# A third PSUM bank pair for the key transposes, and bank-by-bank matmul order in the first and last chunk of each stretch

A Trainium2 kernel in raw Bass, reviewed for correctness before it was run.

## The reference

~~~python
import numpy as np
import jax
import jax.numpy as jnp
def _softmax(x, axis=-1):
    return jax.nn.softmax(x, axis=axis)
def _gelu(x):
    return jax.nn.gelu(x, approximate=True)
def _silu(x):
    return jax.nn.silu(x)
def _sigmoid(x):
    return jax.nn.sigmoid(x)
def _layernorm(x, axis=-1, eps=1e-05):
    m = jnp.mean(x, axis=axis, keepdims=True)
    v = jnp.var(x, axis=axis, keepdims=True)
    return (x - m) / jnp.sqrt(v + eps)
def _scatter_add(tgt, idx, src, axis=0):
    return tgt.at[idx].add(src)
def _segment_sum(src, seg, n):
    return jax.ops.segment_sum(src, seg, n)
kernel_name = 'mk_gnn_preln_d1_gnn_r8_b86b4c'
def setup_inputs(seed: int=0):
    np.random.seed(seed)
    _w = jnp.asarray
    def _rec_inputs():
        import jax
        import jax.numpy as jnp
        _gk = jax.random.key(seed)
        x = -0.000202 + 1 * jax.random.normal(jax.random.fold_in(_gk, 1), (12500, 64), jnp.float32)
        src = jax.random.randint(jax.random.fold_in(_gk, 2), (400000,), 0, 12500, jnp.int32)
        dst = jax.random.randint(jax.random.fold_in(_gk, 3), (400000,), 0, 12500, jnp.int32)
        _o = jnp.argsort(dst, stable=True)
        src = src[_o]
        dst = dst[_o]
        return (x, src, dst)
    x, src, dst = _rec_inputs()
    def _L0_gnn_setup():
        import jax, jax.numpy as jnp
        import numpy as np
        N = 12500
        E = 150000
        D = 64
        L = 3
        key = jax.random.key(seed)
        ks = jax.random.split(key, 8)
        s = 1.0 / np.float32(np.sqrt(D))
        x = jax.random.normal(ks[0], (N, D), jnp.float32)
        edge_index = jax.random.randint(ks[1], (2, E), 0, N, dtype=jnp.int32)
        W1 = jax.random.normal(ks[2], (L, D, D), jnp.float32) * s
        b1 = jnp.zeros((L, D), jnp.float32)
        W2 = jax.random.normal(ks[3], (L, D, D), jnp.float32) * s
        b2 = jnp.zeros((L, D), jnp.float32)
        Wf = jax.random.normal(ks[4], (D, D), jnp.float32) * s
        bf = jnp.zeros((D,), jnp.float32)
        return {'x': x, 'edge_index': edge_index, 'W1': W1, 'b1': b1, 'W2': W2, 'b2': b2, 'Wf': Wf, 'bf': bf}
    _L0_gnn_all = _L0_gnn_setup()
    _L0_gnn_in = {k: v for k, v in _L0_gnn_all.items() if k in ('W1', 'b1', 'W2', 'b2', 'Wf', 'bf')}
    del _L0_gnn_all
    return {'x': x, 'src': src, 'dst': dst, 'L0_gnn_W1': _L0_gnn_in['W1'], 'L0_gnn_b1': _L0_gnn_in['b1'], 'L0_gnn_W2': _L0_gnn_in['W2'], 'L0_gnn_b2': _L0_gnn_in['b2'], 'L0_gnn_Wf': _L0_gnn_in['Wf'], 'L0_gnn_bf': _L0_gnn_in['bf']}
def reference(x, src, dst, L0_gnn_W1, L0_gnn_b1, L0_gnn_W2, L0_gnn_b2, L0_gnn_Wf, L0_gnn_bf):
    import jax
    import jax.numpy as jnp
    def _L0_gnn_ref(x, edge_index, W1, b1, W2, b2, Wf, bf):
        import jax, jax.numpy as jnp
        import numpy as np
        N = 12500
        E = 150000
        D = 64
        L = 3
        row, col = (edge_index[0], edge_index[1])
        h = x
        for l in range(L):
            def mlp(z):
                return jnp.maximum(z @ W1[l] + b1[l], 0.0) @ W2[l] + b2[l]
            msgs = mlp(h[col])
            agg = jax.ops.segment_sum(msgs, row, num_segments=N)
            h = mlp(h + agg)
        return h @ Wf + bf
    edge_index = jnp.stack([src, dst])
    h = jnp.maximum(_layernorm(x, axis=-1), 0.0)
    x = x + _L0_gnn_ref(h, edge_index, L0_gnn_W1, L0_gnn_b1, L0_gnn_W2, L0_gnn_b2, L0_gnn_Wf, L0_gnn_bf)
    return x
_drawn_inputs = setup_inputs
def setup_inputs(seed=0):
    import zlib
    import numpy as np
    out = dict(_drawn_inputs(seed))
    spreads = {'L0_gnn_b1': (0.0, 0.1), 'L0_gnn_b2': (0.0, 0.1), 'L0_gnn_bf': (0.0, 2.0)}
    factors = {'x': 119.276}
    for name, (base, spread) in spreads.items():
        noise = np.random.default_rng([zlib.crc32(name.encode()), seed]).standard_normal(out[name].shape)
        drawn = base * np.exp(spread * noise) if base else spread * noise
        out[name] = jnp.asarray(drawn.astype(out[name].dtype))
    for name, factor in factors.items():
        out[name] = (out[name] * factor).astype(out[name].dtype)
    return out
~~~

## The kernel before

This version passed the check below.

Parts that the change does not touch are left out, as marked.

~~~python
from contextlib import ExitStack
import numpy as np
import concourse.bass as bass
from concourse import mybir
from concourse.alu_op_type import AluOpType as ALU
F32, F16, F8 = mybir.dt.float32, mybir.dt.float16, mybir.dt.float8e4
I32, U16, U8 = mybir.dt.int32, mybir.dt.uint16, mybir.dt.uint8
ACT = mybir.ActivationFunctionType
AX = mybir.AxisListType
ds = bass.ds
P = 128
N, D, L, E = 12500, 64, 3, 400000
KT = -(-N // P)
NP = KT * P
TAIL = N - (KT - 1) * P
GN = 4
HALF = NP // 2
HALF_T = KT // 2
HI = P // GN
LO = HALF // HI
TG = P // GN
MAIN, OVER = 128, 64
WIN = MAIN + OVER
GRAN = 16
ROWS = E // GRAN
FAN = 128
TOP = -(-ROWS // FAN)
LAST_START = ROWS - WIN // GRAN
WT = -(-KT * TG // P)
KG = 5
PAIRS = TG // 2
TRIO = 3
WAVE = 4
MAINS = 2 * WAVE
WKEYS = WAVE * TRIO
BATCH = 2
KINDS = 3
KEYS = KINDS * PAIRS * TRIO
NIBBLE = 16
COUNT_UNIT = 2.0 ** -9
LO_BITS = 9
PK = 100
PC = E // PK
ROUND = 12582912.0
BIG = 1 << 24
HOTS = 4
PSLOTS = 3
BUILD = KT // 2
TB = PAIRS // BATCH
IB = 2 * TB
TW = PAIRS // WAVE
IW = 2 * TW
WB = WAVE // BATCH
KEEP_LAG = 2
WITH = LO + 2
NB = 448
SBB = 4
SBC = NB * SBB
SBH = SBC // 2
SBT = SBC // P
SB = NP // SBC
CK = 7
CH = KT // CK
RING = 4
WIDE = 2
SLOT_LOADS = [len(range(s, CH, RING)) for s in range(RING)]
ORDER = [c for c in range(CH) if c % SB < SB - 1] + [SB - 1, CH - 1]
EARLY = CH - 2
EARLY_PEAKS = 2 * (SB - 1)
SCALED = 2.0 ** 10
SCALED_LIMIT = 2.0 ** 15
EPS = 1e-5
LN_SUM_TO_MEAN = 1.0 / D
def gnn_kernel(nc, x, src, dst, W1, b1, W2, b2, Wf, bf, out):
    ctx = ExitStack()
    with ctx:
        def sb(name, shape, dt):
            return ctx.enter_context(nc.sbuf_tensor(name, shape, dt))
        def sem(name):
            return ctx.enter_context(nc.semaphore(name))
        def scratch(name, shape, dt):
            return nc.dram_tensor(name, shape, dt, kind="Internal").ap()
# ... lines 83 to 104 left out
        ones16 = sb("ones16", [P, 2], F16)
        iota = sb("iota", [P, LO], F16)
        node_i = sb("node_i", [P, WT], I32)
        node = sb("node", [P, WT], F32)
# ... lines 109 to 120 left out
        ARENA = 95232
        arena = sb("arena", [P, ARENA], U8)
        def view(at, shape, dt, rows=P):
            size = {F32: 4, I32: 4, F16: 2, U8: 1}[dt]
            n = size * int(np.prod(shape))
            assert at % 4 == 0 and at + n <= ARENA
            v = arena[0:rows, at:at + n].bitcast(dt)
            if len(shape) == 2:
# ... lines 129 to 139 left out
        first_f, at = view(at, [TOP], F32, 1)
        keys, at = view(0, [KINDS, 4 * WT, KEYS // KINDS], F16)
        win, end = view(at, [WT, WIN], I32)
        win_row, end = view(end, [KG, WIN], I32)
# ... lines 144 to 146 left out
        compare_fan = hT[:, WT * FAN:2 * WT * FAN].rearrange("p (t f) -> p t f", f=FAN)
        col_key, end = view(ARENA - 2 * KINDS * WT * 2 * P, [WT, 2 * P], F16)
        row_key, end = view(end, [WT, 2 * P], F16)
        weight, end = view(end, [WT, 2 * P], F16)
        assert end <= ARENA
        hot_c, at = view(at, [HOTS, WKEYS, WITH], F16)
        hot_r, at = view(at, [HOTS, WKEYS, P], F16)
        stage, at = view(at, [2 * TG, LO], U8)
        key_now = sb("key_now", [P, 2, KEYS, 2], F16)
        over_weight = sb("over_weight", [P, 2, TW, WAVE], F32)
        hS = sb("hS", [D, 2 * P], F32)
        uS = sb("uS", [D, 2 * P], F32)
        row_edges, _ = view(ARENA - 2 * BUILD * IB * 2 * BATCH, [BUILD * IB, 2 * BATCH], F16)
        ring, at = view(0, [RING, CK * SBH], U8)
        spread, at = view(at, [WIDE, 2, CK * SBH], U8)
        zP, at = view(at, [SBC], F32)
        U, at = view(at, [SBC], F32, D)
# ... lines 164 to 188 left out
        ps = ctx.enter_context(nc.psum_tensor("ps", [P, 8, 512], F32))
        s = {n: sem(n) for n in (
# ... lines 191 to 194 left out
            "quotients_made", "x_centred", "squares_made", "columns_found", "columns_kept",
            "keys_made", "keys_turned", "mains_kept", "overs_kept", "keys_copied", "overs_copied", "rows_made", "hots_made", "overs_weighted", "inverses_made", "batch_multiplied", "batch_kept",
            "counts_stored_0", "counts_stored_1",
            "h_copied", "hidden0_done", "hidden0_kept", "message0_done", "message_kept",
            "peak_found", "peak_made", "peak_shared", "scale_made", "upper_made", "parts_made",
            "counts_unpacked", "counts_used", "sums_done", "sums_read", "u_done", "u_kept", "h_done", "h_kept", "h_saved",
            "v_done", "v_kept", "m_done", "m_kept", "x_again", "out_done", "out_made", "out_read", "out_stored",
            "good_made", "good_shared", "verdict",
        )}
        gs = {n: sem("general_" + n) for n in (
            "tensor", "scalar", "vector", "loaded", "stored", "zeros_made", "agg_cleared", "below_made")}
        es = [{n: sem(f"edges_{n}_{l}") for n in (
            "dst_loaded", "src_loaded", "messages", "sums", "vector", "tensor", "added")} for l in range(L)]
        windows_gathered = [sem(f"windows_gathered_{n}") for n in range(WT // KG)]
        counts_loaded = [sem(f"counts_loaded_{r}") for r in range(RING)]
        counts_stored = [s["counts_stored_0"], s["counts_stored_1"]]
        chain = [0]
        def link(ins, eng):
            chain[0] += 1
            ins.then_inc(s["vector_chain"], 1)
            eng.wait_ge(s["vector_chain"], chain[0])
        passed = {e: sem(f"waits_passed_{e}") for e in ("sync", "scalar", "tensor", "gpsimd")}
        def wait_alone(eng, semaphore, value):
            eng.wait_ge(semaphore, value)
            if not isinstance(value, int):
                eng.sem_inc(passed[{"SP": "sync", "Activation": "scalar", "PE": "tensor", "Pool": "gpsimd"}[eng.engine.name]], 1)
        TILE_SIGNALS = {"tensor": [3] + [6] * (L - 1) + [4], "scalar": [2] + [4] * (L - 1) + [3],
                        "vector": [2] + [3] * (L - 1) + [3], "loaded": [16] + [32] * (L - 1) + [48],
                        "stored": [16] + [32] * (L - 1) + [16]}
        EDGE_CHUNKS = E // P
        def tiles_before(kind, l, t):
            each = TILE_SIGNALS[kind]
            return t * each[l + 1] + KT * sum(each[:l + 1])
        def general(eng, tile, edges):
            eng.wait_ge(s["verdict"], 1)
            fine = eng.value_load(good_i[0:1, 0:1], min_val=0, max_val=1)
            with eng.If(fine < 1):
                for l in range(-1, L):
                    if tile is not None:
                        with eng.Fori(0, KT - 1) as i:
                            tile(l, i)
                        tile(l, KT - 1)
                    if edges is not None and l < L - 1:
                        edges(l + 1)
        def key_bank(n):
            banks = ps[:, 4 + 2 * (n % 2):6 + 2 * (n % 2), :].rearrange("p two n -> p (two n)").bitcast(F16).rearrange(
                "p (two n) -> p two n", two=2)
            return banks[:, :, 0:KINDS * P].rearrange("p two (j g) -> p two j g", g=P)
        def key_rows(n):
            return keys[:, :, 4 * n:4 * n + 4, :].rearrange("p j k (b c) -> p j (k b) c", c=WKEYS)
        block = ctx.enter_context(nc.Block())
        @block.sync
        def _(sp):
            sp.dma_start(dst_t, dst.rearrange("(p c) -> p c", p=PK)).then_inc(s["dst_loaded"], 16)
            sp.dma_start(src_t, src.rearrange("(p c) -> p c", p=PK)).then_inc(s["src_loaded"], 16)
            weights = [(W1s[0:D], W1.rearrange("l k m -> k l m")), (W1s[D:P], W1.rearrange("l k m -> k l m")),
                       (W2s[:], W2.rearrange("l k m -> k l m")), (Wfs[:], Wf), (b1s[:], b1.rearrange("l d -> d l")),
                       (b2s[:], b2.rearrange("l d -> d l")),
                       (b2row[:], b2.rearrange("l d -> (l d)").partition_broadcast(P)), (bfrow[:], bf.partition_broadcast(P))]
            for to, frm in weights:
                if to.ndim == 3 and to.shape[0] == P and frm.ndim == 2:
                    to = to.rearrange("p l d -> p (l d)")
                with nc.allow_non_contiguous_dma(reason="192 biases"):
                    sp.dma_start(to, frm).then_inc(s["weights_loaded"], 16)
            sp.wait_ge(s["firsts_made"], 1)
            sp.wait_ge(s["pad_made"], 1)
            sp.dma_start(firsts_dram[0:ROWS].rearrange("(p c) -> p c", p=PK), firsts).then_inc(s["firsts_stored"], 16)
            sp.dma_start(firsts_dram[ROWS:].rearrange("(p c) -> p c", p=1), pad_i[:]).then_inc(s["firsts_stored"], 16)
            sp.wait_ge(s["firsts_stored"], 32)
            with nc.allow_non_contiguous_dma(reason="one number of each row"):
                sp.dma_start(first_i, firsts_dram.rearrange("(p r f) -> p r f", p=1, f=FAN)[:, :, 0]).then_inc(
                    s["tops_loaded"], 16)
            sp.wait_ge(s["packed_made"], 1)
            sp.dma_start(packed_dram.rearrange("(p c) -> p c", p=PK), pc).then_inc(s["packed_stored"], 16)
            sp.wait_ge(s["h0_made"], 1)
            sp.dma_start(h0_dram.rearrange("(k p) d -> p k d", p=P), msg[:]).then_inc(s["h0_stored"], 16)
            with sp.Fori(0, BUILD) as i:
                for u in range(2):
                    wait_alone(sp, s["batch_kept"], i * IB + (u + 1) * TB)
                    sp.dma_start(counts_dram[ds(i * 2 + u, 1)].rearrange("k g p n -> p (k g) n"),
                                 stage[:, u * TG:(u + 1) * TG, :]).then_inc(counts_stored[u], 16)
            sp.wait_ge(counts_stored[0], 16 * BUILD)
# ... lines 277 to 279 left out
            def load_stretch(sbase, l, first):
                g = sbase + l * SB
                for c in range(CH):
                    r = c % RING
                    if c >= RING:
                        wait_alone(sp, s["counts_unpacked"], g * CH + (c - RING + 1))
                    elif not first:
                        before = max(k for k in range(CH) if k % RING == r)
                        wait_alone(sp, s["counts_unpacked"], g * CH + (before + 1 - CH))
                    sp.dma_start(ring[:, r, :].rearrange("p (k n) -> p k n", k=CK),
                                 counts_rows[ORDER[c]][:, :, ds(sbase * SBH, SBH)]).then_inc(counts_loaded[r], 16)
            def load_x(sbase):
                for w in range(2):
                    sp.dma_start(x_t[:, 7 * w:7 * w + 7, :],
                                 x[ds((sbase - 1) * SBH + w * HALF, SBH), :].rearrange("(k p) d -> p k d", p=P)).then_inc(
                        s["x_again"], 16)
            for l in range(L):
                load_stretch(0, l, l == 0)
                with sp.Fori(1, SB) as i:
# ... lines 299 to 301 left out
                    if l == L - 1:
                        wait_alone(sp, s["out_made"], 2 * i)
                        for w in range(2):
                            sp.dma_start(out[ds((i - 1) * SBH + w * HALF, SBH), :].rearrange("(k p) d -> p k d", p=P),
                                         out_t[:, 7 * w:7 * w + 7, :]).then_inc(s["out_stored"], 16)
            sp.wait_ge(s["out_made"], 2 * (SB - 1))
            last = (SB - 1) * SBH
            pieces = [(slice(0, 7), last, P), (slice(7, SBT - 1), last + HALF, P), (slice(SBT - 1, SBT), (KT - 1) * P, TAIL)]
            for t, at, n in pieces:
                rows = (t.stop - t.start - 1) * P + n
# ... lines 312 to 320 left out
            def tile(l, i):
                rows = ds(i * P, P)
                n = TAIL if isinstance(i, int) else P
                sp.dma_start(tile_h, (h0_dram if l <= 0 else h_dram)[rows, :]).then_inc(gs["loaded"], 16)
                if l >= 0:
# ... lines 326 to 349 left out
        def _(pool):
# ... lines 351 to 383 left out
            pool.wait_ge(s["h0_kept"], -(-KT // 4))
            pool.wait_ge(s["mains_kept"], WT)
            pool.wait_ge(s["overs_kept"], WT)
            def copy_keys(i, u, first):
                if not first:
# ... lines 389 to 423 left out
            def save_h(l, i):
                pool.wait_ge(s["h_kept"], (i + l * SB) * SBB + SBB)
                for w in range(2):
                    nc.gpsimd.tensor_copy(hT[0:D, ds(i * SBH + w * HALF, SBH)], hN[:, w * SBH:(w + 1) * SBH]).then_inc(
                        s["h_saved"], 1)
            share_peak(0)
# ... lines 430 to 453 left out
        def _(dve):
# ... lines 455 to 517 left out
            def keep_overs(n):
# ... lines 519 to 521 left out
                v.tensor_copy(to[0:OVER], over[0:OVER, :, :, :, 0])
                v.tensor_copy(to[OVER:P], over[OVER:P, :, :, :, 1]).then_inc(s["overs_kept"], 1)
            for n in range(WT // KG):
                make_keys(n)
                for m in range((n - 1) * KG if n else 0, n * KG):
                    keep_overs(m)
            for m in range(WT - KG, WT):
                keep_overs(m)
            dve.wait_ge(s["overs_kept"], WT)
            def hot_tile(i, first):
                def compare_keys(out, width, key):
                    v_shape = [P, WKEYS, width // 2, 2]
                    return v.tensor_tensor(
# ... lines 535 to 578 left out
            def lower_parts(l, n):
                t = slice(ORDER[n] * CK, (ORDER[n] + 1) * CK)
                dve.wait_ge(s["scale_made"], l + 1)
                dve.wait_ge(s["upper_made"], l * CH + n + 1)
                v.scalar_tensor_tensor(parts[:, t, D:P], msg[:, t, :], scal[:, l, 5:6], parts[:, t, 0:D], ALU.mult,
                                       ALU.subtract).then_inc(s["parts_made"], 1)
# ... lines 585 to 588 left out
            def unpack(sbase, l, c, after):
                g = sbase + l * SB + after
                dve.wait_ge(counts_loaded[c % RING], (g * SLOT_LOADS[c % RING] + c // RING + 1) * 16)
                if c >= WIDE:
                    dve.wait_ge(s["counts_used"], g * (CH - 1) + c - WIDE + 1)
                elif not (isinstance(g, int) and g == 0):
                    if c == WIDE - 1:
                        dve.wait_ge(s["sums_done"], g * SBB)
                    else:
                        dve.wait_ge(s["counts_used"], g * (CH - 1))
                packed = ring[:, c % RING, :].bitcast(U16)
                v.tensor_scalar(spread[:, c % WIDE, 0, :].bitcast(U16), packed, 0x0F0F, None, ALU.bitwise_and)
                v.tensor_scalar(spread[:, c % WIDE, 1, :].bitcast(U16), packed, 4, 0x0F0F, ALU.logical_shift_right,
                                ALU.bitwise_and).then_inc(s["counts_unpacked"], 1)
            def read_sums(l, i):
                g = i + l * SB
                for b in range(SBB):
                    dve.wait_ge(s["sums_done"], g * SBB + b + 1)
                    if l and b == 0:
                        dve.wait_ge(s["h_saved"], 2 * l * SB)
                    cols = slice(b * NB, (b + 1) * NB)
                    v.scalar_tensor_tensor(zP[:, cols], ps[:, b, 0:NB], scal[:, l, 6:7],
                                           hT[:, ds(i * SBH + b // 2 * HALF + b % 2 * NB, NB)], ALU.mult,
                                           ALU.add).then_inc(s["sums_read"], 1)
            def finish(l, i, w):
                g = i + l * SB
# ... lines 615 to 623 left out
                else:
# ... lines 625 to 629 left out
                    dve.wait_ge(s["m_kept"], g * 2 + w + 1)
                    dve.wait_ge(s["x_again"], 32 * i + (48 if isinstance(i, int) and i == SB - 1 else 32))
                    v.tensor_tensor(out_t[:, t, :], out_t[:, t, :], x_t[:, t, :], ALU.add).then_inc(s["out_made"], 1)
            def stretch(l, i, before, last=False):
                if before:
                    read_sums(*before)
# ... lines 636 to 720 left out
        def _(act):
# ... lines 722 to 724 left out
            act.wait_ge(s["x_centred"], 1)
            a.activation(parts[:].rearrange("p k c -> p (k c)").bitcast(F32).rearrange("p (k d) -> p k d", d=D), msg[:],
                         ACT.Square).then_inc(s["squares_made"], 1)
            act.wait_ge(s["variance_made"], 1)
            a.activation(stat[:, 2, :], stat[:, 1, :], ACT.Sqrt).then_inc(s["root_made"], 1)
            def keep_mains(n):
                act.wait_ge(s["keys_turned"], n + 1)
                a.copy(key_rows(n)[:, :, :, 0:MAINS],
                       key_bank(n)[:, 0, :, :].rearrange("p j (b c) -> p j b c", c=MAINS)).then_inc(s["mains_kept"], 1)
            turns = -(-KT // 4)
            for n in range(turns):
# ... lines 736 to 749 left out
            def weight_overs(i, q):
# ... lines 751 to 755 left out
                for n in range(q % WB * BATCH, (q % WB + 1) * BATCH):
                    rows = hot_r[:, slot, MAINS + n, :]
                    last = a.activation(rows, rows, ACT.Copy, scale=over_weight[:, q // TB, q // WB % TW, n:n + 1])
                last.then_inc(s["overs_weighted"], 1)
            def keep_batch(i, q, first):
                slot = q % PSLOTS
                if q % TB == 0 and not first:
                    act.wait_ge(counts_stored[q // TB], i * 16)
                wait_alone(act, s["batch_multiplied"], i * IB + q + 1)
                g = q * 2 * BATCH
                banks = ps[:, 2 * slot:2 * slot + 2, 0:BATCH * WITH].rearrange("p k (pair n) -> p k pair n", n=WITH)
                a.activation(stage[:, g:g + 2 * BATCH, :].rearrange("p (pair k) n -> p k pair n", k=2),
                             banks[:, :, :, 0:LO], ACT.Copy)
                a.activation(row_edges[:, ds(i * IB + q, 1), :].rearrange("p a (pair k) -> p k (a pair)", k=2),
                             banks[:, :, :, LO], ACT.Copy).then_inc(s["batch_kept"], 1)
            def keep_tile(i, first):
                for q in range(IB):
                    weight_overs(i, q)
                    if q >= KEEP_LAG:
                        keep_batch(i, q - KEEP_LAG, first)
                    elif not first:
                        keep_batch(i - 1, IB + q - KEEP_LAG, True)
                    if q == 3:
                        act.wait_ge(s["hidden0_done"], i + 1)
                        if not first:
                            act.wait_ge(s["message0_done"], i)
                        a.activation(uS[:], ps[0:D, 6, 0:2 * P], ACT.Relu, bias=b1s[:, 0:1]).then_inc(
# ... lines 783 to 788 left out
            def epilogue(l, i):
                g = i + l * SB
                for b in range(SBB):
                    act.wait_ge(s["u_done"], g * SBB + b + 1)
                    a.activation(U[:, b * NB:(b + 1) * NB], ps[0:D, 4 + b % 2, 0:NB], ACT.Relu,
                                 bias=b1s[:, l:l + 1]).then_inc(s["u_kept"], 1)
                for b in range(SBB):
                    act.wait_ge(s["h_done"], g * SBB + b + 1)
                    if b == 0 and l < L - 1 and not (isinstance(i, int) and g == 0):
                        act.wait_ge(s["h_saved"], 2 * g)
                    if b == 0 and l == L - 1:
                        act.wait_ge(s["h_saved"], 2 * (L - 1) * SB)
                    a.activation(hN[:, b * NB:(b + 1) * NB], ps[0:D, 4 + b % 2, 0:NB], ACT.Identity,
                                 bias=b2s[:, l:l + 1]).then_inc(s["h_kept"], 1)
                for b in range(SBB if l < L - 1 else 0):
                    act.wait_ge(s["v_done"], g * SBB + b + 1)
                    a.activation(V[:, b * NB:(b + 1) * NB], ps[0:D, 4 + b % 2, 0:NB], ACT.Relu,
                                 bias=b1s[:, l + 1:l + 2]).then_inc(s["v_kept"], 1)
            def upper_parts(l, n):
                t = slice(ORDER[n] * CK, (ORDER[n] + 1) * CK)
                if l:
                    last = l * SB - 1
                    if n < CH - 1:
                        act.wait_ge(s["counts_used"], last * (CH - 1) + n + 1)
                    else:
                        act.wait_ge(s["sums_done"], (last + 1) * SBB)
                    if n >= EARLY:
                        act.wait_ge(s["m_kept"], last * 2 + n - EARLY + 1)
                a.activation(parts[:, t, 0:D], msg[:, t, :], ACT.Copy, scale=scal[:, l, 5:6]).then_inc(s["upper_made"], 1)
            act.wait_ge(s["message_kept"], BUILD)
            act.wait_ge(s["scale_made"], 1)
            for n in range(CH):
                upper_parts(0, n)
            for l in range(L):
                epilogue(l, 0)
                with act.Fori(1, SB - 1) as i:
                    epilogue(l, i)
                if l < L - 1:
                    act.wait_ge(s["scale_made"], l + 2)
                    for n in range(EARLY):
                        upper_parts(l + 1, n)
                epilogue(l, SB - 1)
                if l < L - 1:
                    for n in range(EARLY, CH):
                        upper_parts(l + 1, n)
            def tile(l, i):
                pe_before = tiles_before("tensor", l, i)
                relu, plain = ACT.Relu, ACT.Identity
                act.wait_ge(gs["tensor"], pe_before + 1)
                a.copy(zT_g, ps[0:D, 0, 0:P]).then_inc(gs["scalar"], 1)
                if l >= 0:
                    act.wait_ge(gs["tensor"], pe_before + 2)
                    a.activation(uT_g, ps[0:D, 1, 0:P], relu, bias=b1s[:, l:l + 1]).then_inc(gs["scalar"], 1)
                    act.wait_ge(gs["tensor"], pe_before + 3)
                    a.activation(hT_g, ps[0:D, 2, 0:P], plain, bias=b2s[:, l:l + 1]).then_inc(gs["scalar"], 1)
                if l < L - 1:
                    act.wait_ge(gs["tensor"], pe_before + (2 if l == -1 else 5))
                    a.activation(vT_g, ps[0:D, 4, 0:P], relu, bias=b1s[:, l + 1:l + 2]).then_inc(gs["scalar"], 1)
            general(act, tile, None)
        @block.tensor
        def _(pe):
            t = nc.tensor
            pe.wait_ge(s["constants_made"], 6)
            pe.wait_ge(s["tops_cast"], 1)
            t.matmul(ps[:, 0, 0:TOP], ones[0:1, :], first_f, start=True, stop=True).then_inc(s["tops_spread"], 1)
            pe.wait_ge(s["h0_made"], 1)
            turns = -(-KT // 4)
            def turn_keys(n):
                pe.wait_ge(s["keys_made"], n // KG + 1)
                pe.wait_ge(s["columns_kept"], n // KG + 1)
                if n >= 2:
                    pe.wait_ge(s["mains_kept"], n - 1)
                    pe.wait_ge(s["overs_kept"], n - 1)
                for j, key in enumerate((row_key, col_key, weight)):
                    for k in range(2):
                        last = t.transpose(key_bank(n)[:, k, j, :], key[:, n, k * P:(k + 1) * P], ident16[:])
                last.then_inc(s["keys_turned"], 1)
            for n in range(turns):
                if n >= 2:
                    pe.wait_ge(s["h0_kept"], n - 1)
                for j in range(min(4, KT - 4 * n)):
                    last = t.transpose(ps[0:D, 2 + n % 2, j * P:(j + 1) * P], msg[:, 4 * n + j, :], ident[:])
                last.then_inc(s["h0_turned"], 1)
                if n >= KG:
                    turn_keys(n - KG)
            for n in range(turns - KG, WT):
                turn_keys(n)
            pe.wait_ge(s["weights_loaded"], 16 * 8)
            pe.wait_ge(s["h0_kept"], -(-KT // 4))
            pe.wait_ge(s["mains_kept"], WT)
            pe.wait_ge(s["overs_kept"], WT)
            def multiply_tile(i, first):
                for q in range(IB):
                    hot, slot = q // WB % HOTS, q % PSLOTS
                    if q % WB == 0:
                        wait_alone(pe, s["hots_made"], i * IW + q // WB + 1)
                        wait_alone(pe, s["inverses_made"], i * IW + q // WB + 1)
                    wait_alone(pe, s["overs_weighted"], i * IB + q + 1)
                    if q >= PSLOTS:
                        wait_alone(pe, s["batch_kept"], i * IB + q - PSLOTS + 1)
                    elif not first:
                        before = max(k for k in range(IB) if k % PSLOTS == slot)
                        wait_alone(pe, s["batch_kept"], i * IB + before + 1 - IB)
                    for n in range(2 * BATCH):
                        pair, k = n // 2, n % 2
                        half = slice(k * OVER, (k + 1) * OVER)
                        main, over = q % WB * 2 * BATCH + n, MAINS + q % WB * BATCH + pair
                        prod = ps[:, 2 * slot + k, pair * WITH:pair * WITH + LO + 1]
                        t.matmul(prod, hot_r[:, hot, main, :], hot_c[:, hot, main, 0:LO + 1], start=True, stop=False)
                        last = t.matmul(prod, hot_r[half, hot, over, :], hot_c[half, hot, over, 0:LO + 1], start=False,
                                        stop=True)
                    last.then_inc(s["batch_multiplied"], 1)
                    if q == 1:
                        wait_alone(pe, s["h_copied"], i + 1)
                        if not first:
                            wait_alone(pe, s["hidden0_kept"], i)
                        t.matmul(ps[0:D, 6, 0:2 * P], W1s[0:D, 0, :], hS[:], start=True, stop=True).then_inc(
                            s["hidden0_done"], 1)
                    if q == 4:
                        wait_alone(pe, s["hidden0_kept"], i + 1)
                        if not first:
                            wait_alone(pe, s["message_kept"], i)
                        for k in range(2):
                            last = t.matmul(ps[:, 7, k * D:(k + 1) * D], uS[:, k * P:(k + 1) * P], W2s[:, 0, :],
                                            start=True, stop=True)
                        last.then_inc(s["message0_done"], 1)
            multiply_tile(0, True)
            with pe.Fori(1, BUILD) as i:
                multiply_tile(i, False)
            def mlp_stage(l, i, n):
                g = i + l * SB
                final = l == L - 1
                steps = ["u01", "u23", "h01", "h23"] + ([] if final else ["v01", "v23"]) + ["m0", "m1"]
                if n >= len(steps):
                    return
                kind, which = steps[n][0], steps[n][1:]
                if kind in "uhv":
                    frm, w, ready, done = {"u": (zP, W1s[:, l, :], "sums_read", "u_done"),
                                           "h": (U, W2s[:, l, :], "u_kept", "h_done"),
                                           "v": (hN, None if final else W1s[0:D, l + 1, :], "h_kept", "v_done")}[kind]
                    for b in (int(c) for c in which):
                        wait_alone(pe, s[ready], g * SBB + b + 1)
                        if kind == "u" and b >= 2:
                            wait_alone(pe, s["u_kept"], g * SBB + b - 1)
                        if kind == "h" and b < 2:
                            wait_alone(pe, s["u_kept"], g * SBB + b + 3)
                        if kind == "h" and b >= 2:
                            wait_alone(pe, s["h_kept"], g * SBB + b - 1)
                        if kind == "v" and b < 2:
                            wait_alone(pe, s["h_kept"], g * SBB + b + 3)
                        if kind == "v" and b >= 2:
                            wait_alone(pe, s["v_kept"], g * SBB + b - 1)
                        t.matmul(ps[0:D, 4 + b % 2, 0:NB], w, frm[:, b * NB:(b + 1) * NB], start=True, stop=True).then_inc(
                            s[done], 1)
                else:
                    w = int(which)
                    if final:
                        frm, weights = hN, Wfs[:]
                        pe.wait_ge(s["h_kept"], (g + 1) * SBB)
                    else:
                        frm, weights = V, W2s[:, l + 1, :]
                        pe.wait_ge(s["v_kept"], (g + 1) * SBB)
                    for k in range(7):
                        c = (7 * w + k) * P
                        last = t.matmul(ps[:, 6 + w, k * D:(k + 1) * D], frm[:, c:c + P], weights, start=True, stop=True)
                    last.then_inc(s["m_done"], 1)
            def multiply_stretch(l, i, before):
                g = i + l * SB
                for c in range(CH):
                    wait_alone(pe, s["counts_unpacked"], g * CH + c + 1)
                    if isinstance(i, int):
                        pe.wait_ge(s["parts_made"], l * CH + c + 1)
                    for k in range(CK):
                        start, stop = c == 0 and k == 0, c == CH - 1 and k == CK - 1
                        for b in range(SBB):
                            if start and not (isinstance(i, int) and g == 0):
                                wait_alone(pe, s["sums_read"], g * SBB + b + 1 - SBB)
                            at = k * SBH + b % 2 * NB
                            last = t.matmul(ps[:, b, 0:NB], parts[:, ORDER[c] * CK + k, :],
                                            spread[:, c % WIDE, b // 2, at:at + NB].bitcast(F8), start=start, stop=stop)
                            if stop:
                                last.then_inc(s["sums_done"], 1)
                    if c < CH - 1:
                        last.then_inc(s["counts_used"], 1)
                    if before:
                        mlp_stage(*before, c)
            for l in range(L):
                multiply_stretch(l, 0, (l - 1, SB - 1) if l else None)
                with pe.Fori(1, SB) as i:
                    multiply_stretch(l, i, (l, i - 1))
            for n in range(8):
                mlp_stage(L - 1, SB - 1, n)
            def tile(l, i):
                act_before = tiles_before("scalar", l, i)
                wait_alone(pe, gs["vector"], tiles_before("vector", l, i) + 1)
                t.transpose(ps[0:D, 0, 0:P], tile_z, ident[:]).then_inc(gs["tensor"], 1)
                wait_alone(pe, gs["scalar"], act_before + 1)
                h = zT_g
                if l >= 0:
                    t.matmul(ps[0:D, 1, 0:P], W1s[0:D, l, :], zT_g, start=True, stop=True).then_inc(gs["tensor"], 1)
                    wait_alone(pe, gs["scalar"], act_before + 2)
                    t.matmul(ps[0:D, 2, 0:P], W2s[:, l, :], uT_g, start=True, stop=True).then_inc(gs["tensor"], 1)
                    if l < L - 1:
                        t.matmul(ps[:, 3, 0:D], uT_g, W2s[:, l, :], start=True, stop=True).then_inc(gs["tensor"], 1)
                    wait_alone(pe, gs["scalar"], act_before + 3)
                    h = hT_g
                if l < L - 1:
                    t.matmul(ps[0:D, 4, 0:P], W1s[0:D, l + 1, :], h, start=True, stop=True).then_inc(gs["tensor"], 1)
                    wait_alone(pe, gs["scalar"], act_before + TILE_SIGNALS["scalar"][l + 1])
                    t.matmul(ps[:, 5, 0:D], vT_g, W2s[:, l + 1, :], start=True, stop=True).then_inc(gs["tensor"], 1)
                else:
                    t.matmul(ps[:, 5, 0:D], h, Wfs[:], start=True, stop=True).then_inc(gs["tensor"], 1)
            def edges(l):
                with pe.Fori(0, EDGE_CHUNKS) as c:
                    wait_alone(pe, es[l]["vector"], c * 7 + 2)
                    t.matmul(ps[:, 6, 0:P], ones[:], e_diag, start=True, stop=True).then_inc(es[l]["tensor"], 1)
                    wait_alone(pe, es[l]["vector"], c * 7 + 3)
                    wait_alone(pe, es[l]["messages"], c * 16 + 16)
                    t.matmul(ps[:, 7, 0:D], e_same, e_msg, start=True, stop=True).then_inc(es[l]["tensor"], 1)
            general(pe, tile, edges)
_INS = ["x", "src", "dst", "L0_gnn_W1", "L0_gnn_b1", "L0_gnn_W2", "L0_gnn_b2", "L0_gnn_Wf", "L0_gnn_bf"]
def kernel(**inputs):
# ... lines 1011 to 1016 left out
    for name in _INS:
        a = _np.ascontiguousarray(inputs[name])
        arrays[f"in_{name}_dram"] = a
        args.append(nc.dram_tensor(f"in_{name}_dram", a.shape, _mybir.dt.from_np(a.dtype), kind="ExternalInput").ap())
    args.append(nc.dram_tensor("out_dram", (N, D), _mybir.dt.float32, kind="ExternalOutput").ap())
# ... lines 1022 to 1025 left out
~~~

## The change

The key transposes rotate over three PSUM bank pairs instead of two, so TensorE can run one more tile ahead of the ScalarE and VectorE copies that empty them. In the aggregation stretches, the first and last chunk now walk one PSUM bank at a time. A stretch can therefore start on bank 0 while the previous sums are still being read from later banks. It can also hand bank 0 over while the remaining banks are still accumulating.

~~~diff
--- before.py
+++ after.py
@@ -236,9 +236,10 @@
                         tile(l, KT - 1)
                     if edges is not None and l < L - 1:
                         edges(l + 1)
         def key_bank(n):
-            banks = ps[:, 4 + 2 * (n % 2):6 + 2 * (n % 2), :].rearrange("p two n -> p (two n)").bitcast(F16).rearrange(
+            at = (0, 4, 6)[n % 3]
+            banks = ps[:, at:at + 2, :].rearrange("p two n -> p (two n)").bitcast(F16).rearrange(
                 "p (two n) -> p two n", two=2)
             return banks[:, :, 0:KINDS * P].rearrange("p two (j g) -> p two j g", g=P)
         def key_rows(n):
             return keys[:, :, 4 * n:4 * n + 4, :].rearrange("p j k (b c) -> p j (k b) c", c=WKEYS)
@@ -855,11 +856,11 @@
             turns = -(-KT // 4)
             def turn_keys(n):
                 pe.wait_ge(s["keys_made"], n // KG + 1)
                 pe.wait_ge(s["columns_kept"], n // KG + 1)
-                if n >= 2:
-                    pe.wait_ge(s["mains_kept"], n - 1)
-                    pe.wait_ge(s["overs_kept"], n - 1)
+                if n >= 3:
+                    pe.wait_ge(s["mains_kept"], n - 2)
+                    pe.wait_ge(s["overs_kept"], n - 2)
                 for j, key in enumerate((row_key, col_key, weight)):
                     for k in range(2):
                         last = t.transpose(key_bank(n)[:, k, j, :], key[:, n, k * P:(k + 1) * P], ident16[:])
                 last.then_inc(s["keys_turned"], 1)
@@ -957,18 +958,20 @@
                 for c in range(CH):
                     wait_alone(pe, s["counts_unpacked"], g * CH + c + 1)
                     if isinstance(i, int):
                         pe.wait_ge(s["parts_made"], l * CH + c + 1)
-                    for k in range(CK):
+                    steps = [(k, b) for k in range(CK) for b in range(SBB)]
+                    if c in (0, CH - 1):
+                        steps.sort(key=lambda step: step[1])
+                    for k, b in steps:
                         start, stop = c == 0 and k == 0, c == CH - 1 and k == CK - 1
-                        for b in range(SBB):
-                            if start and not (isinstance(i, int) and g == 0):
-                                wait_alone(pe, s["sums_read"], g * SBB + b + 1 - SBB)
-                            at = k * SBH + b % 2 * NB
-                            last = t.matmul(ps[:, b, 0:NB], parts[:, ORDER[c] * CK + k, :],
-                                            spread[:, c % WIDE, b // 2, at:at + NB].bitcast(F8), start=start, stop=stop)
-                            if stop:
-                                last.then_inc(s["sums_done"], 1)
+                        if start and not (isinstance(i, int) and g == 0):
+                            wait_alone(pe, s["sums_read"], g * SBB + b + 1 - SBB)
+                        at = k * SBH + b % 2 * NB
+                        last = t.matmul(ps[:, b, 0:NB], parts[:, ORDER[c] * CK + k, :],
+                                        spread[:, c % WIDE, b // 2, at:at + NB].bitcast(F8), start=start, stop=stop)
+                        if stop:
+                            last.then_inc(s["sums_done"], 1)
                     if c < CH - 1:
                         last.then_inc(s["counts_used"], 1)
                     if before:
                         mlp_stage(*before, c)
~~~

## The check

The check is the build for the chip, then a run in the instruction-level simulator with its race detector on. The run must end, and the outputs must be finite and agree with the reference within bounds. The ways it can end:

A. it passes
B. a data race: two accesses to the same memory (SBUF, PSUM or DRAM) that nothing orders, a PSUM bank conflict among them
C. a semaphore race: a wait that different increments can meet, or an increment or clear that is not ordered with a wait and can change what the wait sees
D. deadlock or hang: instructions wait on each other for ever, whether the build finds the cycle, the simulator stops, or the run times out
E. NaN or inf turns up in an output or on the way
F. wrong values: finite, but they differ from the reference by more than the check allows
G. a read of memory that was never written or still holds another tile's data, or an access out of bounds
H. the build refuses the kernel: no space, an operand or instruction that the hardware rules do not allow, or a check of the builder such as low-precision accumulation
I. the chip stops the program with an error

## The review, before the run

Sizes: KT = 98, WT = 25, KG = 5, CH = 14, CK = 7, SBB = 4, SB = 7, WIDE = 2.

**Key banks, rotation.** `at = (0, 4, 6)[n % 3]` gives pairs 0-1, 4-5 and 6-7. The h0 transposes running alongside use `2 + n % 2`, so banks 2 and 3, which stay disjoint. Tile n reuses the pair of tile n-3. The guard is `mains_kept >= n - 2` and `overs_kept >= n - 2`, which means tiles 0..n-3 are emptied. At n = 3 it asks for 1, so tile 0 is out. The distance matches.

**Readers.** `keep_mains` takes half 0 through `key_bank(n)`, so ScalarE reads bank `at`. `keep_overs` takes the other half on VectorE, so bank `at + 1`. The definition of `over` is left out, but it should come from the same helper and follow the change. The two readers therefore stay on different banks.

**Bank 0, earlier use.** This place deserves the least trust. `ps[:, 0, 0:TOP]` receives the spread tops (196 fp32 columns, bank 0 only), and its reader is in lines left out. The first transpose into bank 0 waits `keys_made >= 1`. Keys come from gathered windows, whose positions come from comparing against the tops. `compare_fan` spans all WT tiles, which suggests the search finishes for every tile before the first `make_keys`. The read then precedes `keys_made` by data dependence and VectorE order. Before the change, `multiply_tile` already rewrote bank 0 behind a similar later signal. No other TensorE write to bank 1 exists before this point, since the tensor block is fully visible.

**Banks 0-1, later use.** `multiply_tile` slot 0 writes banks 0-1 only after `mains_kept` and `overs_kept` reach WT. Its first matmul in each region has `start=True`, so bits left by fp16 transposes do not matter.

**Layout.** Each transpose writes 128 contiguous fp16 elements at a 256-byte step, three per bank, 768 of 2048 bytes. The bitcast is the same at `at = 0`.

**Stretch order.** `steps.sort(key=lambda step: step[1])` is stable, so each bank sees k = 0..6 in order. Per bank the accumulation order is unchanged, and so are the sums. `start` falls on k = 0 of chunk 0 and `stop` on k = 6 of chunk 13, once per bank.

**Start guard.** Each bank's `sums_read >= g*SBB + b + 1 - SBB` still stands directly before its first matmul. VectorE may be reading bank b+1 while TensorE fills bank b, which are different banks.

**Stop signal.** `sums_done` increments in the order b = 0..3, each now after all 28 - 7·(3-b) matmuls of the chunk up to that bank. `read_sums` for b waits `g*SBB + b + 1`, so its bank is complete. TensorE then writes only later banks.

**Buffer release.** `counts_used` hangs on `last`, which is (k = 6, b = 3) in either order. The spread slot of chunk 13 is freed at `sums_done >= g*SBB`, and the last parts chunk at `(last + 1) * SBB`. Both need all four banks, so early bank-0 signals free nothing.

**zP.** `read_sums` may overwrite zP sooner. The previous u matmuls were issued after chunks 0 and 1, long before any chunk-13 signal. `mlp_stage` at c = 13 returns without work.

**Deadlock.** In the stretch, TensorE's sequence of waits and increments is the same; only plain matmuls move between them. In `turn_keys` the waits are looser. Neither can add a cycle.

**Semaphores.** No semaphore gains a producer. Totals stay 25 for keys, 13 `counts_used` and 4 `sums_done` per stretch.

**Python scope.** `steps` in `multiply_stretch` is local and does not touch the list in `mlp_stage`.

Chances: A 92%, B 4%, C 0.5%, D 1%, E 0.3%, F 1%, G 0.5%, H 0.5%, I 0.2%.

Forecast: A

## The result

The version passed the check.

## Which parts matter

Each of these was run through the same check:

- the change without its part at lines 240 to 240 (from `banks = ps[:, 4 + 2 * (n % 2):6 + 2 * (n % 2), :].rearrange("p two n -`) of the kernel before: failed with a data race ("PsumBankConflict: PSUM bank conflict (core 0): PE WRITE(ps) and the earlier Activation READ(ps) both use PSUM bank 4, partitions 0-31, and nothing orders them: the earlier instruction is Activation instruction #12 and engine PE is only synchronized with Activation instructions through #11. Two engines may not access one 2048-byte PSUM bank within the same 32-partition quadrant at the same time, reads included and whether or not their bytes overlap (here partitions 0-127 on Activation and 0-127 on PE): the bank is one single-ported RAM per partition and t")
- the change without its part at lines 859 to 861 (from `if n >= 2:`) of the kernel before: passed the check
- the change without its part at lines 961 to 970 (from `for k in range(CK):`) of the kernel before: passed the check

## Why

The change has two independent parts. The first moves the key transposes from two PSUM bank pairs to three and loosens their waits. The second sorts the matmuls of the first and last chunk by bank.

**Key banks and waits.** With `at = (0, 4, 6)[n % 3]`, tile n reuses the pair of tile n-3. The guard `if n >= 3:` with `mains_kept` and `overs_kept` at `n - 2` means that tiles 0 to n-3 have been copied out. At n = 3 it asks for 1, which is tile 0, the last holder of banks 0-1. Tiles 0, 1 and 2 wait for neither signal, so each needs its own pair, and that pair must be free of any earlier use.

The run without line 240 shows that the looser waits depend on the third pair. With the old two-pair `key_bank` and the new waits, tiles 0 and 2 share banks 4-5, and nothing makes tile 2 wait for tile 0. The tool reported a PE write and an earlier Activation read on "PSUM bank 4" that "nothing orders". Bank 4 is the half that `keep_mains` reads through `key_bank(n)[:, 0, :, :]`. The report gives no tile number; the count above explains how such a race can arise.

The reverse mix, three pairs with the old waits, passed. Those waits ask for one tile more than the reuse needs.

**Neighbours of the new pair.** The h0 transposes interleaved with `turn_keys` write `ps[0:D, 2 + n % 2, ...]`, banks 2 and 3. A third pair at banks 2-3 would have shared them with the h0 tiles under waits that do not cover those tiles (not run). Later, `multiply_tile` writes banks 0-1 as slot 0, after `pe.wait_ge(s["mains_kept"], WT)` and the same wait on `overs_kept`.

**Bank 0 and the spread tops.** The matmul into `ps[:, 0, 0:TOP]` comes earlier on TensorE. Its reader is in lines left out. The first key transpose waits for `keys_made` and `columns_kept`, and the passing run with the race detector on agrees that the read is ordered. The printed code does not show the exact chain.

**Order inside a stretch.** `steps.sort(key=lambda step: step[1])` is stable, so each bank still takes k = 0 to 6 in order. The accumulation order per bank is unchanged, `start` comes first and `stop` last.

Each bank keeps its own guard directly before its first matmul: `wait_alone(pe, s["sums_read"], g * SBB + b + 1 - SBB)`. Asking only for bank 0's count could let TensorE write banks 1 to 3 while VectorE still reads them (not run; part of VectorE's order is in lines left out).

`sums_done` still rises in the order b = 0 to 3, so `g * SBB + b + 1` in `read_sums` names a finished bank. TensorE then writes only higher banks in that chunk.

**Releases.** `counts_used` hangs on `last`, which is (k = 6, b = 3) in both orders. Had it been raised after bank 0's seventh matmul, `unpack` could have overwritten `spread` while the other banks still needed it (not run). The slot of chunk 13 and the last parts wait for all four `sums_done`.

**Deadlock.** The sort leaves TensorE's order of waits and increments in a stretch as it was, and the key waits only became looser.

The version without the sort also passed, so correctness does not rest on it. No run shows whether either part gains time, or tests the fallback path separately.

## On a chip

The pass does not show whether the extra run-ahead and the bank-by-bank order save any time on a chip; nothing shown measures that. The Trainium skill's PSUM page says that hardware neither arbitrates nor stalls on a bank collision but reports an error and can return wrong data, so avoiding such collisions on a chip rests on the same semaphore waits that the race detector accepted.

## The review in hindsight

The forecast was right. The deciding step was the distance count: "At n = 3 it asks for 1, so tile 0 is out. The distance matches." The same count, made with two pairs, explains the race in the run without line 240. The stretch argument also held: a stable sort, a guard per bank, `stop` in order, and `counts_used` on the same final matmul.

One supporting remark was weak. For the tops in bank 0 the review said that `multiply_tile` already rewrote the bank "behind a similar later signal". That signal is `mains_kept` and `overs_kept` at WT, far later than the first `keys_made`, so it does not vouch for the new early write. The data-dependence argument beside it was the useful one. It had to stay an inference because the reader is in lines left out, and the review said where its trust was lowest.

The review also did not state that tiles 0 to 2 wait for neither `mains_kept` nor `overs_kept`. Tile 2 is the first that needs the third pair; with two pairs the new wait would be one tile short for every later tile as well.

## What to carry to other kernels

When a change adds a buffer to a rotation and loosens the reuse wait, count both together: the wait must cover the tile that last held the same slot, and the first tiles that skip the wait must all have different slots, each already free of whatever used that memory before the rotation. Here the looser wait without the extra bank pair was a PSUM bank conflict, while the extra pair with the old wait passed. When matmuls are reordered by bank, check that each bank keeps its own accumulation order and its own read guard, and that shared release signals still follow the last use.
